# A change to a kernel

A Trainium2 kernel in Tile for eight cores. Each change is traced through the code before it is run; then its result is given, and at the end why.

## The inputs

From the reference program:

~~~python
kernel_name = 'mk_adj_resnorm_d2_adj_512_ea45e1'
~~~

The reference program's inputs, by name, type and shape, before any split over the cores:

~~~text
x: bfloat16 [3327, 512]
adj: bfloat16 [3327, 3327]
L0_gnn_W: bfloat16 [4, 512, 128]
L0_gnn_b: bfloat16 [4, 128]
L0_gnn_a_self: bfloat16 [4, 128]
L0_gnn_a_neigh: bfloat16 [4, 128]
L1_gnn_W_sa: bfloat16 [512, 512]
L1_gnn_a_sa: bfloat16 [1, 1024]
L1_gnn_W_gcnb: bfloat16 [512, 512]
L1_gnn_b_gcnb: bfloat16 [512]
L1_gnn_Wa: bfloat16 [1, 1024]
L1_gnn_ba: bfloat16 [1]
L1_gnn_Wb: bfloat16 [1, 1024]
L1_gnn_bb: bfloat16 [1]
~~~

## The kernel

This version passes the check below.

~~~python
from concourse import mybir
import concourse.bass as bass
from concourse import bass_isa
from concourse.expressions import smin
from concourse.masks import make_identity
BF = mybir.dt.bfloat16
F32 = mybir.dt.float32
ALU = mybir.AluOpType
AF = mybir.ActivationFunctionType
ET = mybir.EngineType
GROUPS = [list(range(8))]
D = 512
H = 4
NR = 416
NJ = [128, 128, 128, 32]
OFF = [0, 128, 288, 256]
POOL_SLOTS = {0, 2, 4, 6, 9, 12, 14, 17, 19, 22}
def ti(s):
    return 3 * (s % 8) + s // 8 if s < 24 else s
def input_shard_spec():
    return {}
def kernel(tc, ins, outs):
    nc = tc.nc
    with tc.manual_schedule(engines={ET.PE, ET.Activation, ET.DVE, ET.Pool, ET.SP}):
        body(tc, nc, ins, outs[0])
def body(tc, nc, ins, out):
    x, adj = ins["x"], ins["adj"]
    pid = nc.partition_id()
    q0 = pid * 128
    ra = pid * 16 + 3072
    rb = smin(pid * 16 + 3200, 3311)
    ctx = []
    def open_pool(**k):
        p = tc.tile_pool(**k)
        ctx.append(p)
        return p.__enter__()
    cst = open_pool(name="cst", bufs=1)
    pp = open_pool(name="psum", bufs=8, space=bass.MemoryType.PSUM)
    work = open_pool(name="work", bufs=2)
    ppool = open_pool(name="ppool", bufs=10)
    def bank(dt=F32):
        return pp.tile([128, 512 if dt == F32 else 1024], dt, name="bank", tag="bank")
    warm = cst.tile([128, D], BF, name="warm")
    nc.vector.memset(warm[:], 0.0)
    A3 = cst.tile([128, 3328], BF, name="A3")
    nc.vector.memset(A3[:], 0.0)
    W0 = cst.tile([128, H, 4, 128], BF, name="W0")
    nc.scalar.dma_start(out=W0[:], in_=ins["L0_gnn_W"][:, :, :].rearrange("h (p c) o -> p h c o", c=4))
    sm = cst.tile([8, 128], BF, name="sm")
    brow = cst.tile([1, 2, D], BF, name="brow")
    Xo = cst.tile([128, 4, D], BF, name="Xo")
    nc.gpsimd.memset(Xo[:, 3, :], 0.0)
    xm = x[0:3072, :].rearrange("(j q) f -> q j f", j=3)
    am = adj[0:3072, :].rearrange("(j q) f -> q j f", j=3)
    nc.sync.dma_start(out=sm[0:4, :], in_=ins["L0_gnn_a_self"][:, :])
    nc.scalar.dma_start(out=sm[4:8, :], in_=ins["L0_gnn_a_neigh"][:, :])
    nc.sync.dma_start(out=Xo[:, 0:3, :], in_=xm[bass.ds(q0, 128), :, :])
    nc.sync.dma_start(out=Xo[0:16, 3, :], in_=x[bass.ds(ra, 16), :])
    nc.sync.dma_start(out=Xo[16:32, 3, :], in_=x[bass.ds(rb, 16), :])
    Ac = [cst.tile([128, 3, 1024 if cc < 3 else 256], BF, name=f"Ac{cc}", tag=f"big{cc}") for cc in range(4)]
    def load_a(eng, cc):
        lo, w = 1024 * cc, (1024 if cc < 3 else 255)
        eng.dma_start(out=Ac[cc][:, :, 0:w], in_=am[bass.ds(q0, 128), :, lo:lo + w])
    load_a(nc.sync, 0)
    nc.sync.dma_start(out=A3[0:16, 0:3327], in_=adj[bass.ds(ra, 16), :])
    nc.sync.dma_start(out=A3[16:32, 0:3327], in_=adj[bass.ds(rb, 16), :])
    nc.scalar.dma_start(out=brow[:, 0, :], in_=ins["L0_gnn_b"][:, :].rearrange("(a h) o -> a (h o)", a=1))
    ident = cst.tile([128, 128], BF, name="ident")
    make_identity(nc, ident[:])
    ones = cst.tile([128, 128], BF, name="ones")
    nc.vector.memset(ones[:], 1.0)
    def filler(k, n=512):
        bw = bank()
        for _ in range(k):
            nc.tensor.matmul(bw[:, 0:n], lhsT=warm[:, 0:128], rhs=warm[:, 0:n], start=True, stop=True)
    filler(12)
    mhalf = cst.tile([128, 1], F32, name="mhalf")
    nc.vector.memset(mhalf[:], -0.5)
    town = cst.tile([128, 4, H], F32, name="town")
    nc.vector.memset(town[:], 0.0)
    sown = cst.tile([128, 4, H], F32, name="sown")
    nc.vector.memset(sown[:], 0.0)
    A25 = cst.tile([128, 4, 128], BF, name="A25")
    nc.gpsimd.memset(A25[:], 0.0)
    def arow(s, j):
        if s == 25:
            return A25[:, j, :]
        if j == 3:
            return A3[:, 128 * s:128 * s + 128]
        return Ac[s // 8][:, j, 128 * (s % 8):128 * (s % 8) + 128]
    aT = cst.tile([128, 8], BF, name="aT")
    b = bank(BF)
    nc.tensor.transpose(b[:, 0:8], sm[:], ident[:8, :8])
    nc.vector.tensor_copy(aT[:], b[:, 0:8])
    def wT_mm(src):
        bs = []
        for h2 in range(2):
            b = bank(BF)
            for hi in range(2):
                for c in range(4):
                    nc.tensor.transpose(b[:, 512 * hi + 128 * c:512 * hi + 128 * c + 128], src(c, 2 * h2 + hi), ident[:])
            bs.append(b)
        return bs
    def wT_ev(bs, dst, engs):
        for h2, b in enumerate(bs):
            dv = dst[:, 2 * h2:2 * h2 + 2, :].rearrange("p a b -> p (a b)")
            if engs[h2] == 0:
                nc.vector.tensor_copy(dv, b[:])
            else:
                nc.scalar.copy(dv, b[:])
    W0T = cst.tile([128, 4, D], BF, name="W0T", tag="WT")
    wT_ev(wT_mm(lambda c, h: W0[:, h, c, :]), W0T, (0, 1))
    XT = cst.tile([128, 4, NR], BF, name="XT", tag="XT")
    for c2 in range(2):
        b = bank(BF)
        bv = b[:].rearrange("p (c n) -> p c n", c=2)
        for ci in range(2):
            for j in range(4):
                nc.tensor.transpose(bv[:, ci, OFF[j]:OFF[j] + NJ[j]], Xo[:, j, (2 * c2 + ci):D:4], ident[:, :NJ[j]])
        nc.vector.tensor_copy(XT[:, 2 * c2:2 * c2 + 2, :], bv[:, :, 0:NR])
    filler(2, 384)
    b = bank()
    Wa = cst.tile([128, 4, 8], BF, name="Wa")
    bv = b[:, 0:32].rearrange("p (c k) -> p c k", c=4)
    for h in range(H):
        for c in range(4):
            nc.tensor.matmul(bv[:, c, h:8:4], lhsT=W0T[:, h, 128 * c:128 * c + 128], rhs=aT[:, h:8:4], start=True, stop=True)
    nc.vector.tensor_copy(Wa[:], bv)
    tall = cst.tile([128, 26, H], F32, name="tall")
    FA = [cst.tile([128, 8 if j < 3 else 2, 516], BF, name=f"FA{j}", tag=f"fa{j}") for j in range(4)]
    AT = cst.tile([128, 26, NR], BF, name="AT")
    abank = {}
    def build_mm(s0):
        b = bank(BF)
        bv = b[:].rearrange("p (c n) -> p c n", c=2)
        for si in range(2):
            for j in range(4):
                nc.tensor.transpose(bv[:, si, OFF[j]:OFF[j] + NJ[j]], arow(s0 + si, j), ident[:, :NJ[j]])
        abank[s0] = bv
    def build_ev(s0, eng):
        if eng == 0:
            nc.vector.tensor_copy(AT[:, s0:s0 + 2, :], abank[s0][:, :, 0:NR])
        else:
            nc.scalar.copy(AT[:, s0:s0 + 2, :], abank[s0][:, :, 0:NR])
    filler(2, 384)
    with tc.collective(replica_groups=GROUPS, shared_outs=[tall[:]] + [f[:] for f in FA], sems=5) as cc:
        sem = cc.sems
        b = bank()
        for j in range(4):
            for c in range(4):
                nc.tensor.matmul(b[:NJ[j], 8 * j:8 * j + 8], lhsT=XT[:, c, OFF[j]:OFF[j] + NJ[j]], rhs=Wa[:, c, :],
                                 start=c == 0, stop=c == 3)
        nc.vector.tensor_copy(town[:, 0:3, :], b[:, 0:24].rearrange("p (j h) -> p j h", h=8)[:, :, 4:8])
        nc.vector.tensor_copy(town[0:32, 3, :], b[0:32, 28:32])
        nc.vector.memset(Ac[1][0:1, 0, 0:2], 0.0)
        inc = cc.remote_dma_broadcast_einops(
            tall[:, 0:24, :].rearrange("p (r j) h -> p r (j h)", j=3), town[:, 0:3, :].rearrange("p j h -> p (j h)"),
            remote_sem=sem[0], repeat="R p f -> S p R f")
        inc += cc.remote_dma_broadcast_einops(tall[:, 24, :], town[0:16, 3, :], remote_sem=sem[0], repeat="R p f -> S (R p) f")
        inc += cc.remote_dma_broadcast_einops(tall[:, 25, :], town[16:32, 3, :], remote_sem=sem[0], repeat="R p f -> S (R p) f")
        nc.vector.tensor_copy(sown[:, 0:3, :], b[:, 0:24].rearrange("p (j h) -> p j h", h=8)[:, :, 0:4])
        nc.vector.tensor_copy(sown[0:32, 3, :], b[0:32, 24:28])
        wown = cst.tile([128, 4, H], F32, name="wown")
        nc.vector.tensor_scalar(wown[:], town[:], 40.0, -40.0, ALU.min, ALU.max)
        nc.scalar.activation(wown[:], wown[:], AF.Exp)
        u = cst.tile([128, H, NR], BF, name="u", tag="u")
        sB = []
        def own_s(h):
            b = bank()
            for c in range(4):
                nc.tensor.matmul(b[:, 0:NR], lhsT=Wa[:, c, h:h + 1].to_broadcast([128, 128]), rhs=XT[:, c, :], start=c == 0, stop=c == 3)
            if h < 3:
                nc.scalar.activation(u[:, h, :], b[:, 0:NR], AF.Exp, scale=0.8)
            else:
                sB.append(b)
        finc = {}
        fbank = {}
        def feats_mm(j):
            n = NJ[j]
            b = bank()
            for c in range(4):
                nc.tensor.matmul(b[:n, :], lhsT=XT[:, c, OFF[j]:OFF[j] + n], rhs=W0[:, :, c, :], start=c == 0, stop=False)
            nc.tensor.matmul(b[:n, :], lhsT=ones[0:1, 0:n], rhs=brow[:, 0, :], start=False, stop=True)
            fbank[j] = b
        def feats(j):
            n = NJ[j]
            b = fbank[j]
            f = cst.tile([128, H, 129], BF, name=f"fo{j}", tag=f"fo{j}")
            nc.vector.tensor_tensor(f[:n, :, 0:128], b[:n, :].rearrange("p (h o) -> p h o", h=H),
                                    wown[:n, j, :].unsqueeze(2).to_broadcast([n, H, 128]), ALU.mult)
            nc.vector.tensor_copy(f[:n, :, 128:129], wown[:n, j, :].unsqueeze(2))
            fs = f[:].rearrange("p h o -> p (h o)")
            if j < 3:
                finc[j] = cc.remote_dma_broadcast_einops(FA[j][:], fs, remote_sem=sem[1 + j], repeat="R p f -> S p R f")
            else:
                i0 = cc.remote_dma_broadcast_einops(FA[3][:, 0, :], fs[0:16], remote_sem=sem[4], repeat="R p f -> S (R p) f")
                i0 += cc.remote_dma_broadcast_einops(FA[3][:, 1, :], fs[16:32], remote_sem=sem[4], repeat="R p f -> S (R p) f")
                finc[3] = i0
        own_s(0)
        own_s(3)
        own_s(1)
        cc.wait_inc(sem[0], inc, acquire=[tall[:]])
        nt8 = cst.tile([128, 26, H], F32, name="nt8")
        nc.vector.tensor_scalar(nt8[:], tall[:], -0.8, None, ALU.mult)
        v = cst.tile([128, 26, H], F32, name="v")
        nc.scalar.activation(v[:], nt8[:], AF.Exp)
        own_s(2)
        build_mm(0)
        load_a(nc.sync, 1)
        build_mm(2)
        feats_mm(0)
        build_mm(4)
        feats_mm(1)
        build_mm(6)
        feats_mm(2)
        feats_mm(3)
        acc = [bank() for _ in range(4)]
        accR = bank()
        def aslice(jn, h):
            q = 4 * jn + h
            return acc[q // 3], 129 * (q % 3)
        pend = []
        done = [0, 0]
        def flush():
            for (P, f) in pend:
                for h in range(H):
                    nc.tensor.matmul(accR[32 * h:32 * h + 32, 0:129], lhsT=P[:, h, OFF[3]:OFF[3] + 32], rhs=f[:, 129 * h:129 * h + 129],
                                     start=done[1] == 0, stop=done[1] == 25, tile_position=(0, 32 * h), skip_group_check=True)
                done[1] += 1
            pend.clear()
        def mm(s, P):
            f = FA[s // 8][:, s % 8, :]
            for jn in range(3):
                for h in range(H):
                    a, o = aslice(jn, h)
                    nc.tensor.matmul(a[:, o:o + 129], lhsT=P[:, h, OFF[jn]:OFF[jn] + 128], rhs=f[:, 129 * h:129 * h + 129],
                                     start=(done[0] == 0 and o == 0), stop=done[0] == 25, skip_group_check=True)
            done[0] += 1
            pend.append((P, f))
            if done[0] in (5, 10, 15, 20, 23, 26):
                flush()
        Ps, Pts, rrs = {}, {}, {}
        due = []
        WsT = cst.tile([128, 4, D], BF, name="WsT", tag="WT")
        Wsa = cst.tile([128, 4, D], BF, name="Wsa")
        aT1 = cst.tile([128, 24], BF, name="aT1")
        V = cst.tile([128, 4, 4], BF, name="V")
        def act_r(i):
            rrs[i] = work.tile([128, NR], F32, name="rr", bufs=3)
            nc.scalar.activation(rrs[i][:], sB[0][:, 0:NR], AF.Relu, bias=tall[:, ti(i), 3:4])
        def mask(i):
            P = ppool.tile([128, H, NR], BF, name="P", tag="P")
            eng = nc.gpsimd if i in POOL_SLOTS else nc.vector
            eng.tensor_tensor(P[:], Pts.pop(i)[:], AT[:, i, :].unsqueeze(1).to_broadcast([128, H, NR]), ALU.mult)
            Ps[i] = P
            due.append((i + (4 if i in POOL_SLOTS and i < 20 else 3 if i in POOL_SLOTS else 1), i))
            due.sort()
        def step(i):
            if i % 2 == 0 and i + 8 < 26:
                build_mm(i + 8)
            Pts[i] = work.tile([128, H, NR], BF, name="Pt", tag="Pt", bufs=4)
            if i + 1 < 26:
                act_r(i + 1)
            nc.scalar.activation(Pts[i][:, 3, :], rrs.pop(i)[:], AF.Exp, scale=0.8, bias=nt8[:, ti(i), 3:4])
            if i % 2 == 1 and i >= 3 and i + 5 < 26:
                build_ev(i + 5, 0 if i in (7, 13) else 1)
            for h in range(3):
                nc.vector.tensor_scalar(Pts[i][:, h, :], u[:, h, :], v[:, ti(i), h:h + 1], None, ALU.max)
            if i > 0:
                mask(i - 1)
            if i in (1, 2, 3):
                feats(i)
            for _ in range(2):
                if i >= 5 and due and due[0][0] <= i - 1:
                    s_ = due.pop(0)[1]
                    mm(s_, Ps.pop(s_))
            if i == 20:
                wsb.append(wT_mm(lambda c, o: Wsa[:, c, 128 * o:128 * o + 128]))
            if i == 24:
                b = bank(BF)
                nc.tensor.transpose(b[:, 0:24], sm1[:], ident[:24, :24])
                nc.scalar.copy(aT1[:], b[:, 0:24])
        wsb = []
        act_r(0)
        step(0)
        build_ev(0, 0)
        feats(0)
        nc.vector.memset(Ac[2][0:1, 0, 0:2], 0.0)
        load_a(nc.sync, 2)
        load_a(nc.sync, 3)
        build_ev(2, 1)
        step(1)
        build_ev(4, 1)
        step(2)
        build_ev(6, 1)
        step(3)
        for j in range(4):
            cc.wait_inc(sem[1 + j], finc[j], acquire=[FA[j][:]])
    nc.vector.memset(Wsa[0:1, 0, 0:2], 0.0)
    nc.sync.dma_start(out=Wsa[:], in_=ins["L1_gnn_W_sa"][:, :].rearrange("(c p) f -> p c f", p=128))
    Wg = cst.tile([128, 4, D], BF, name="Wg")
    nc.sync.dma_start(out=Wg[:], in_=ins["L1_gnn_W_gcnb"][:, :].rearrange("(c p) f -> p c f", p=128))
    sm1 = cst.tile([24, 128], BF, name="sm1")
    nc.sync.dma_start(out=sm1[0:8, :], in_=ins["L1_gnn_a_sa"][:, :].rearrange("a (c p) -> (a c) p", p=128))
    nc.sync.dma_start(out=sm1[8:16, :], in_=ins["L1_gnn_Wa"][:, :].rearrange("a (c p) -> (a c) p", p=128))
    nc.sync.dma_start(out=sm1[16:24, :], in_=ins["L1_gnn_Wb"][:, :].rearrange("a (c p) -> (a c) p", p=128))
    nc.sync.dma_start(out=brow[:, 1, :], in_=ins["L1_gnn_b_gcnb"][:].rearrange("(a f) -> a f", a=1))
    bab = cst.tile([1, 2], BF, name="bab")
    nc.sync.dma_start(out=bab[:, 0:1], in_=ins["L1_gnn_ba"][:].rearrange("(a f) -> a f", a=1))
    nc.sync.dma_start(out=bab[:, 1:2], in_=ins["L1_gnn_bb"][:].rearrange("(a f) -> a f", a=1))
    flg = cst.tile([1, 1], mybir.dt.int32, name="flg")
    for i in range(4, 26):
        step(i)
        if i == 6:
            tmx = cst.tile([128, 2], F32, name="tmx")
            nc.vector.tensor_reduce(tmx[:, 0:1], tall[:].rearrange("p a b -> p (a b)"), mybir.AxisListType.X, ALU.max, apply_absolute_value=True)
            nc.vector.tensor_reduce(tmx[:, 1:2], sown[:].rearrange("p a b -> p (a b)"), mybir.AxisListType.X, ALU.max, apply_absolute_value=True)
            tmb = cst.tile([128, 2], BF, name="tmb")
            nc.vector.tensor_scalar(tmb[:], tmx[:], 40.0, None, ALU.is_gt)
        if i == 8:
            bq = bank()
            for k in range(2):
                nc.tensor.matmul(bq[0:1, 0:1], lhsT=tmb[:, k:k + 1], rhs=ones[:, 0:1], start=k == 0, stop=k == 1)
            nc.vector.tensor_copy(flg[:], bq[0:1, 0:1])
        if i == 13:
            unsafe = nc.values_load(flg[0:1, 0:1], min_val=0, max_val=256)
        if i == 23:
            tc.mark_branch_hint_location("safe")
        if i == 11:
            nc.gpsimd.tensor_copy(A25[:, 0:3, 0:112], Ac[3][:, :, 128:240])
            nc.gpsimd.tensor_copy(A25[:, 0:3, 113:128], Ac[3][:, :, 240:255])
            nc.gpsimd.tensor_copy(A25[0:32, 3, 0:112], A3[0:32, 3200:3312])
            nc.gpsimd.tensor_copy(A25[0:32, 3, 113:128], A3[0:32, 3312:3327])
    mask(25)
    wT_ev(wsb[0], WsT, (1, 1))
    for _, s in due:
        if s < 25:
            mm(s, Ps.pop(s))
    flush()
    def true_max_attention():
        sown_b = cst.tile([128, H, NR], F32, name="sown_b", tag="big0")
        top = cst.tile([128, H, NR], F32, name="top", tag="big1")
        tb = lambda q, s: q[:, ti(s), :].unsqueeze(2).to_broadcast([128, H, NR])
        b = bank()
        for h in range(H):
            for c in range(4):
                nc.tensor.matmul(b[:, 0:NR], lhsT=Wa[:, c, h:h + 1].to_broadcast([128, 128]), rhs=XT[:, c, :], start=c == 0, stop=c == 3)
            nc.scalar.copy(sown_b[:, h, :], b[:, 0:NR])
        nc.gpsimd.memset(top[:], -3e38)
        tcl = work.tile([128, 26, H], F32, name="tcl", bufs=1)
        nc.vector.tensor_scalar(tcl[:], tall[:], 40.0, -40.0, ALU.min, ALU.max)
        def rowmax(at_, t_, c_, f, st):
            z = cst.tile([128, H, NR], F32, name="fz", tag="big2")
            mk = ppool.tile([128, 2 * H, NR // 2], BF, name="fm", tag="P")[:].rearrange("p a b -> p (a b)").bitcast(F32)[:, 0:NR]
            nc.gpsimd.tensor_scalar(mk, at_, 1e10, -1e10, ALU.mult, ALU.add)
            nc.gpsimd.tensor_tensor(z[:], mk.unsqueeze(1).to_broadcast([128, H, NR]), t_, ALU.add)
            nc.vector.tensor_tensor(top[:], top[:], z[:], ALU.max)
        def every(fn, head, tail):
            head(AT[:, 24, :], tb(tall, 24), tb(tcl, 24), FA[3][:, 0, :], True)
            with tc.For_i(0, 8) as r:
                for j in range(3):
                    fn(AT[:, bass.ds(r + 8 * j, 1), :].rearrange("p a n -> p (a n)"),
                       tall[:, bass.ds(3 * r + j, 1), :].rearrange("p a h -> p (a h)").unsqueeze(2).to_broadcast([128, H, NR]),
                       tcl[:, bass.ds(3 * r + j, 1), :].rearrange("p a h -> p (a h)").unsqueeze(2).to_broadcast([128, H, NR]),
                       FA[j][:, bass.ds(r, 1), :].rearrange("p a f -> p (a f)"), False)
            tail(AT[:, 25, :], tb(tall, 25), tb(tcl, 25), FA[3][:, 1, :], False)
        every(rowmax, rowmax, rowmax)
        tmax = cst.tile([128, H, NR], F32, name="fz", tag="big2")
        nc.gpsimd.partition_all_reduce(tmax[:].rearrange("p h n -> p (h n)"), top[:].rearrange("p h n -> p (h n)"), 128, bass_isa.ReduceOp.max)
        nc.vector.tensor_tensor(top[:], tmax[:], sown_b[:], ALU.add)
        nc.vector.scalar_tensor_tensor(top[:], top[:], 0.2, top[:], ALU.mult, ALU.max)
        def weigh(at_, t_, c_, f, st, dst=None):
            z = cst.tile([128, H, NR], F32, name="fz", tag="big2")
            nc.vector.tensor_tensor(z[:], sown_b[:], t_, ALU.add)
            nc.vector.scalar_tensor_tensor(z[:], z[:], 0.2, z[:], ALU.mult, ALU.max)
            nc.vector.tensor_tensor(z[:], top[:], z[:], ALU.subtract)
            nc.scalar.activation(z[:], z[:], AF.Relu)
            nc.gpsimd.tensor_tensor(z[:], z[:], c_, ALU.add)
            P = dst if dst is not None else ppool.tile([128, H, NR], BF, name="P", tag="P")
            nc.scalar.activation(P[:], z[:], AF.Exp, scale=-1.0)
            nc.gpsimd.tensor_tensor(P[:], P[:], at_.unsqueeze(1).to_broadcast([128, H, NR]), ALU.mult)
            if dst is not None:
                return
            fc = ppool.tile([128, 2 * H, NR // 2], BF, name="fc", tag="P")[:].rearrange("p a b -> p (a b)")[:, 0:516]
            nc.scalar.copy(fc, f)
            f = fc
            for jn in range(3):
                for h in range(H):
                    a, o = aslice(jn, h)
                    nc.tensor.matmul(a[:, o:o + 129], lhsT=P[:, h, OFF[jn]:OFF[jn] + 128], rhs=f[:, 129 * h:129 * h + 129],
                                     start=(st and o == 0), stop=False, skip_group_check=True)
            for h in range(H):
                nc.tensor.matmul(accR[32 * h:32 * h + 32, 0:129], lhsT=P[:, h, OFF[3]:OFF[3] + 32], rhs=f[:, 129 * h:129 * h + 129],
                                 start=st, stop=False, tile_position=(0, 32 * h), skip_group_check=True)
        every(weigh, weigh, lambda *q: weigh(*q, dst=Ps[25]))
    with tc.If(unsafe > 0, preferred_fallthrough_block=True, label="safe"):
        true_max_attention()
    mm(25, Ps.pop(25))
    bbB = cst.tile([128, D], BF, name="bbB")
    babB = cst.tile([128, 2], F32, name="babB")
    xab = cst.tile([128, 4, 2], F32, name="xab")
    cb = bank()
    nc.tensor.matmul(cb[:, 0:D], lhsT=ones[0:1, :], rhs=brow[:, 1, :], start=True, stop=True)
    cb2 = bank()
    nc.tensor.matmul(cb2[:, 0:2], lhsT=ones[0:1, :], rhs=bab[:], start=True, stop=True)
    b = bank()
    bv = b[:, 0:8].rearrange("p (c k) -> p c k", c=4)
    for c in range(4):
        for oc in range(4):
            nc.tensor.matmul(bv[:, c, :], lhsT=WsT[:, oc, 128 * c:128 * c + 128], rhs=aT1[:, oc:8:4], start=oc == 0, stop=oc == 3)
    vbank = bv
    def ln_a(y, p, eps):
        st = work.tile([128, 6], F32, name="st")
        nc.vector.bn_stats(st[p, :], y)
        return st, y, p, eps
    def ln_b(q):
        st, y, p, eps = q
        mv = work.tile([128, 2], F32, name="mv", bufs=3)
        nc.vector.bn_aggr(mv[p, :], st[p])
        rstd = work.tile([128, 1], F32, name="rstd", bufs=3)
        ve = work.tile([128, 1], F32, name="ve")
        nc.vector.tensor_scalar(ve[p, :], mv[p, 1:2], eps, None, ALU.add)
        nc.gpsimd.tensor_tensor(rstd[p, :], ve[p, :], mhalf[p, :], ALU.pow)
        return y, p, mv, rstd
    def ln_c(q, dst):
        y, p, mv, rstd = q
        nc.vector.tensor_scalar(dst, y, mv[p, 0:1], rstd[p, :], ALU.subtract, ALU.mult)
    at = cst.tile([128, 4, D], BF, name="at")
    rzs = {}
    def norm_rz(j):
        rz = rzs[j] = work.tile([128, H], F32, name="rz", bufs=4)
        if j < 3:
            h = 0
            while h < H:
                a, o = aslice(j, h)
                k = min(H - h, 3 - o // 129)
                nc.vector.reciprocal(rz[:, h:h + k], a[:, o + 128:o + 129 * k:129])
                h += k
        else:
            nc.vector.reciprocal(rz[:, 0:1], accR[:, 128:129])
    def norm_at(j):
        rz = rzs[j]
        if j < 3:
            for h in range(H):
                a, o = aslice(j, h)
                if j == 0 and h >= 2:
                    nc.vector.tensor_scalar(at[:, j, 128 * h:128 * h + 128], a[:, o:o + 128], rz[:, h:h + 1], 0.0, ALU.mult, ALU.max)
                else:
                    nc.scalar.activation(at[:, j, 128 * h:128 * h + 128], a[:, o:o + 128], AF.Relu, scale=rz[:, h:h + 1])
        else:
            for h in range(H):
                nc.scalar.activation(at[0:32, 3, 128 * h:128 * h + 128], accR[32 * h:32 * h + 32, 0:128], AF.Relu,
                                     scale=rz[32 * h:32 * h + 32, 0:1])
    x1 = cst.tile([128, 4, D], BF, name="x1")
    nc.gpsimd.memset(x1[:, 3, :], 0.0)
    x1T = cst.tile([128, 4, NR], BF, name="x1T", tag="XT")
    XA = [cst.tile([128, 8 if j < 3 else 2, D], BF, name=f"XA{j}", tag=f"big{j}") for j in range(4)]
    HA = [cst.tile([128, 8 if j < 3 else 2, D], BF, name=f"HA{j}", tag=f"fa{j}") for j in range(4)]
    sro = cst.tile([128, 4], F32, name="sro")
    nc.gpsimd.memset(sro[:], 0.0)
    sra = cst.tile([128, 26], F32, name="sra")
    nsr = cst.tile([128, 26], F32, name="nsr")
    esr = cst.tile([128, 26], F32, name="esr")
    slB = cst.tile([128, NR], F32, name="slB", tag="sB")
    esl = cst.tile([128, NR], BF, name="esl")
    e1s = {}
    def e_act(g):
        s0, ns = 4 * g, min(4, 26 - 4 * g)
        e1s[g] = work.tile([128, H, NR], BF, name="E1", tag="Pt", bufs=4)
        for k in range(ns):
            t_ = ti(s0 + k)
            nc.scalar.activation(e1s[g][:, k, :], slB[:], AF.Exp, scale=-1.0, bias=nsr[:, t_:t_ + 1])
    with tc.collective(replica_groups=GROUPS, shared_outs=[sra[:]] + [t[:] for t in XA + HA], sems=8) as cc:
        sem = cc.sems
        xinc = {}
        def send_x(j, k=0):
            if j == 0:
                cs = slice(256 * k, 256 * k + 256)
                xinc[0, k] = cc.remote_dma_broadcast_einops(XA[0][:, :, cs], x1[:, 0, cs], remote_sem=sem[1 + 4 * k], repeat="R p f -> S p R f")
            elif j < 3:
                xinc[j] = cc.remote_dma_broadcast_einops(XA[j][:], x1[:, j, :], remote_sem=sem[1 + j], repeat="R p f -> S p R f")
            else:
                i0 = cc.remote_dma_broadcast_einops(XA[3][:, 0, :], x1[0:16, 3, :], remote_sem=sem[4], repeat="R p f -> S (R p) f")
                i0 += cc.remote_dma_broadcast_einops(XA[3][:, 1, :], x1[16:32, 3, :], remote_sem=sem[4], repeat="R p f -> S (R p) f")
                xinc[3] = i0
        bsr = bank()
        ys = {}
        def y_add(j):
            n = NJ[j]
            ys[j] = work.tile([128, D], BF, name="y", bufs=3)
            nc.vector.tensor_tensor(ys[j][:n, :], at[:n, j, :], Xo[:n, j, :], ALU.add)
        def bn(j):
            ys[j] = ln_a(ys[j][:NJ[j], :], slice(0, NJ[j]), 1e-5)
        def ag(j):
            ys[j] = ln_b(ys[j])
        def x_fin(j):
            n = NJ[j]
            ln_c(ys.pop(j), x1[:n, j, :])
            if j == 0:
                send_x(0, 0)
                send_x(0, 1)
            elif j == 1:
                send_x(1)
        def x_t(j):
            n = NJ[j]
            b = bank(BF)
            bv = b[:, 0:512].rearrange("p (c n) -> p c n", c=4)
            for c in range(4):
                nc.tensor.transpose(bv[:, c, 0:n], x1[:, j, 128 * c:128 * c + 128], ident[:, :n])
            nc.scalar.copy(x1T[:, :, OFF[j]:OFF[j] + n], bv[:, :, 0:n])
        hown, hbank, hinc = {}, {}, {}
        def h_mm(j):
            n = NJ[j]
            hbank[j] = bank()
            for c in range(4):
                if j == 3:
                    for q in range(4):
                        nc.tensor.matmul(hbank[3][32 * q:32 * q + 32, 0:128], lhsT=x1T[:, c, OFF[3]:OFF[3] + 32], rhs=Wsa[:, c, 128 * q:128 * q + 128],
                                         start=c == 0, stop=c == 3, tile_position=(0, 32 * q), skip_group_check=True)
                    continue
                nc.tensor.matmul(hbank[j][:n, :], lhsT=x1T[:, c, OFF[j]:OFF[j] + n], rhs=Wsa[:, c, :], start=c == 0, stop=c == 3)
        def h_ev(j):
            n = NJ[j]
            hown[j] = cst.tile([128, D], BF, name=f"ho{j}", tag=f"fo{j}")
            if j < 3:
                nc.scalar.copy(hown[j][:], hbank[j][:])
            else:
                for q in range(4):
                    nc.scalar.copy(hown[3][0:32, 128 * q:128 * q + 128], hbank[3][32 * q:32 * q + 32, 0:128])
        def send_h(j):
            if j < 3:
                hinc[j] = cc.remote_dma_broadcast_einops(HA[j][:], hown[j][:], remote_sem=sem[6 + j // 2], repeat="R p f -> S p R f")
            else:
                i0 = cc.remote_dma_broadcast_einops(HA[3][:, 0, :], hown[3][0:16, :], remote_sem=sem[7], repeat="R p f -> S (R p) f")
                i0 += cc.remote_dma_broadcast_einops(HA[3][:, 1, :], hown[3][16:32, :], remote_sem=sem[7], repeat="R p f -> S (R p) f")
                hinc[j] = i0
        def sr_mm(j):
            n = NJ[j]
            for c in range(4):
                nc.tensor.matmul(bsr[:n, 4 * j:4 * j + 3], lhsT=x1T[:, c, OFF[j]:OFF[j] + n], rhs=V[:, c, 1:4], start=c == 0, stop=c == 3)
        norm_rz(0)
        norm_at(0)
        norm_rz(1)
        norm_at(1)
        y_add(0)
        bn(0)
        ag(0)
        norm_rz(2)
        norm_at(2)
        norm_rz(3)
        norm_at(3)
        nc.scalar.copy(V[:, :, 0:2], vbank)
        nc.scalar.copy(V[:, :, 2:4], aT1[:].rearrange("p (k i) -> p i k", i=8)[:, 4:8, 1:3])
        nc.scalar.copy(bbB[:], cb[:, 0:D])
        nc.scalar.copy(babB[:], cb2[:, 0:2])
        filler(4)
        y_add(1)
        x_fin(0)
        bn(1)
        y_add(2)
        ag(1)
        x_t(0)
        filler(3)
        bn(2)
        x_fin(1)
        y_add(3)
        ag(2)
        x_t(1)
        sr_mm(0)
        filler(1)
        h_mm(0)
        bn(3)
        x_fin(2)
        ag(3)
        x_t(2)
        h_ev(0)
        sr_mm(1)
        h_mm(1)
        x_fin(3)
        x_t(3)
        h_ev(1)
        sr_mm(2)
        sr_mm(3)
        for k in range(2):
            cc.wait_inc(sem[1 + 4 * k], xinc[0, k], acquire=[XA[0][:, :, 256 * k:256 * k + 256]])
        accT = [bank() for _ in range(4)]
        def a_half(half):
            for s in range(8):
                for c in (2 * half, 2 * half + 1):
                    nc.tensor.matmul(accT[c][:, 0:NR], lhsT=XA[0][:, s, 128 * c:128 * c + 128], rhs=AT[:, s, :], start=s == 0, stop=False)
        nc.vector.tensor_copy(sro[:, 0:3], bsr[:, 0:12:4])
        nc.vector.tensor_copy(sro[0:32, 3:4], bsr[0:32, 12:13])
        bsv = bsr[:, 0:16].rearrange("p (j k) -> p j k", k=4)
        nc.vector.tensor_tensor(xab[:, 0:3, :], bsv[:, 0:3, 1:3], babB[:].unsqueeze(1).to_broadcast([128, 3, 2]), ALU.add)
        nc.vector.tensor_tensor(xab[0:32, 3, :], bsv[0:32, 3, 1:3], babB[0:32, :], ALU.add)
        inc = cc.remote_dma_broadcast_einops(sra[:, 0:24].rearrange("p (r j) -> p r j", j=3), sro[:, 0:3], remote_sem=sem[0], repeat="R p f -> S p R f")
        inc += cc.remote_dma_broadcast_einops(sra[:, 24:25], sro[0:16, 3:4], remote_sem=sem[0], repeat="R p f -> S (R p) f")
        inc += cc.remote_dma_broadcast_einops(sra[:, 25:26], sro[16:32, 3:4], remote_sem=sem[0], repeat="R p f -> S (R p) f")
        send_x(2)
        send_x(3)
        b = bank()
        for c in range(4):
            nc.tensor.matmul(b[:, 0:NR], lhsT=V[:, c, 0:1].to_broadcast([128, 128]), rhs=x1T[:, c, :], start=c == 0, stop=c == 3)
        a_half(0)
        h_mm(2)
        h_mm(3)
        nc.scalar.activation(esl[:], b[:, 0:NR], AF.Exp, scale=-0.01)
        nc.vector.tensor_copy(slB[:], b[:, 0:NR])
        cc.wait_inc(sem[0], inc, acquire=[sra[:]])
        nc.vector.tensor_scalar(nsr[:], sra[:], -1.0, None, ALU.mult)
        nc.scalar.activation(esr[:], sra[:], AF.Exp, scale=-0.01)
        e_act(0)
        e_act(1)
        h_ev(2)
        h_ev(3)
        for j in range(4):
            send_h(j)
        for j in range(1, 4):
            cc.wait_inc(sem[1 + j], xinc[j], acquire=[XA[j][:]])
        for k in range(2):
            cc.wait_inc(sem[6 + k], hinc[2 * k] + hinc[2 * k + 1], acquire=[HA[2 * k][:], HA[2 * k + 1][:]])
    x1d = cst.tile([128, 4, D], BF, name="x1d")
    esum = cst.tile([128, NR], F32, name="esum")
    CH = ((0, 288, (0, 1, 3)), (288, NR, (2,)))
    es, eqs = [], []
    def e_dve(g):
        s0, ns = 4 * g, min(4, 26 - 4 * g)
        E1 = e1s.pop(g)
        Eq = ppool.tile([128, H, NR], BF, name="Eq", tag="P")
        E2 = work.tile([128, H, NR], BF, name="E2", tag="Pt", bufs=4)
        for k in range(ns):
            t_ = ti(s0 + k)
            nc.vector.tensor_scalar(E2[:, k, :], esl[:], esr[:, t_:t_ + 1], None, ALU.mult)
        nc.vector.tensor_tensor(E1[:, 0:ns, :], E1[:, 0:ns, :], E2[:, 0:ns, :], ALU.min)
        nc.vector.tensor_tensor(Eq[:, 0:ns, :], E1[:, 0:ns, :], AT[:, s0:s0 + ns, :], ALU.mult)
        eqs.append(Eq)
        for k in range(ns):
            es.append(Eq[:, k, :])
            if s0 + k == 1:
                nc.gpsimd.tensor_tensor(esum[:], es[0], es[1], ALU.add)
            elif 1 < s0 + k < 16:
                nc.gpsimd.tensor_tensor(esum[:], esum[:], Eq[:, k, :], ALU.add)
    def xcol(s, c):
        return XA[s // 8][:, s % 8, 128 * c:128 * c + 128]
    tsT = cst.tile([128, 4, NR], BF, name="tsT", tag="u")
    ab = cst.tile([128, 4, 2], F32, name="ab")
    gb = cst.tile([128, 4, D], BF, name="gb")
    rden = cst.tile([128, 4], F32, name="rden")
    gbk = {}
    def gates_mm(j):
        n = NJ[j]
        ns = slice(OFF[j], OFF[j] + n)
        b = bank()
        for c in range(4):
            nc.tensor.matmul(b[:n, 0:2], lhsT=tsT[:, c, ns], rhs=aT1[:, 8 + c:24:8], start=c == 0, stop=c == 3)
        g = bank()
        for c in range(4):
            if j < 3:
                nc.tensor.matmul(g[:n, :], lhsT=tsT[:, c, ns], rhs=Wg[:, c, :], start=c == 0, stop=c == 3)
            else:
                for q in range(4):
                    nc.tensor.matmul(g[32 * q:32 * q + 32, 0:128], lhsT=tsT[:, c, ns], rhs=Wg[:, c, 128 * q:128 * q + 128],
                                     start=c == 0, stop=c == 3, tile_position=(0, 32 * q), skip_group_check=True)
        gbk[j] = b, g
    gts = {}
    def gates_ev1(j):
        n = NJ[j]
        b, g = gbk.pop(j)
        nc.vector.tensor_tensor(ab[:n, j, :], b[:n, 0:2], xab[:n, j, :], ALU.add)
        nc.scalar.activation(ab[:n, j, :], ab[:n, j, :], AF.Tanh, scale=0.5)
        gt = gts[j] = work.tile([128, D], F32, name="gt", bufs=1)
        if j < 3:
            nc.vector.tensor_tensor(gt[:n, :], g[:n, :], bbB[:n, :], ALU.add)
        else:
            for q in range(4):
                nc.vector.tensor_tensor(gt[0:32, 128 * q:128 * q + 128], g[32 * q:32 * q + 32, 0:128],
                                        bbB[32 * q:32 * q + 32, 128 * q:128 * q + 128], ALU.add)
    def gates_ev2(j):
        n = NJ[j]
        nc.vector.tensor_scalar(ab[:n, j, :], ab[:n, j, :], 0.5, 0.5, ALU.mult, ALU.add)
        nc.scalar.activation(gb[:n, j, :], gts[j][:n, :], AF.Copy, scale=ab[:n, j, 1:2])
    sp, spb = {}, {}
    spool = cst.tile([128, 12, 256], BF, name="spool", tag="A3")
    def split_prep(w):
        j, k = w
        r = slice(64 * k, 64 * k + 64)
        q = sp[w] = {}
        q["xab"] = cst.tile([128, 2], F32, name=f"sxab{j}{k}")
        q["x"] = spool[:, 6 * j + 3 * k - 6, :]
        q["ab"] = cst.tile([128, 2], F32, name=f"sab{j}{k}")
        q["gb"] = spool[:, 6 * j + 3 * k - 5, :]
        q["rd"] = cst.tile([128, 1], F32, name=f"srd{j}{k}")
        for t in range(2):
            p = slice(64 * t, 64 * t + 64)
            nc.scalar.copy(q["xab"][p, :], xab[r, j, :])
            nc.scalar.mul(q["x"][p], x1[r, j, 256 * t:256 * t + 256], 2.0)
    def split_tiles(w, fn):
        o = OFF[w[0]] + 64 * w[1]
        for t in range(2):
            fn(slice(o, o + 64), slice(64 * t, 64 * t + 64), slice(256 * t, 256 * t + 256), (0, 64 * t))
    def split_gates_mm(w):
        q = sp[w]
        j, k = w
        if k == 0:
            spb[j] = bank(), bank()
        b, g = spb[j]
        q["b"], q["d"], q["g"] = b[:, 8 * k:8 * k + 2], b[:, 8 * k + 4:8 * k + 5], g[:, 256 * k:256 * k + 256]
        for c in range(4):
            split_tiles(w, lambda ns, p, f, tp: nc.tensor.matmul(q["b"][p, 0:2], lhsT=tsT[:, c, ns], rhs=aT1[:, 8 + c:24:8], start=c == 0, stop=c == 3,
                                                                 tile_position=tp, skip_group_check=True))
        for c in range(4):
            split_tiles(w, lambda ns, p, f, tp: nc.tensor.matmul(q["g"][p], lhsT=tsT[:, c, ns], rhs=Wg[:, c, f], start=c == 0, stop=c == 3,
                                                                 tile_position=tp, skip_group_check=True))
        split_tiles(w, lambda ns, p, f, tp: nc.tensor.matmul(q["d"][p, 0:1], lhsT=esb[:, ns], rhs=ones[:, 0:1], start=True, stop=True,
                                                             tile_position=tp, skip_group_check=True))
    def split_gates_ev1(w):
        q = sp[w]
        nc.vector.tensor_tensor(q["ab"][:], q["b"], q["xab"][:], ALU.add)
        nc.scalar.activation(q["ab"][:], q["ab"][:], AF.Tanh, scale=0.5)
        gt = gts[w] = work.tile([128, D], F32, name="gt", bufs=1)
        nc.vector.tensor_tensor(gt[:, 0:256], q["g"], bbS[:], ALU.add)
        nc.vector.tensor_scalar(q["rd"][:], q["d"], 1e-5, None, ALU.add)
        nc.vector.reciprocal(q["rd"][:], q["rd"][:])
    def split_gates_ev2(w):
        q = sp[w]
        nc.vector.tensor_scalar(q["ab"][:], q["ab"][:], 0.5, 0.5, ALU.mult, ALU.add)
        nc.scalar.activation(q["gb"], gts[w][:, 0:256], AF.Copy, scale=q["ab"][:, 1:2])
        nc.vector.tensor_tensor(q["rd"][:], q["rd"][:], q["ab"][:, 0:1], ALU.mult)
    def split_e_mm(w):
        q = sp[w]
        q["e"] = bank()
        for s in range(26):
            h = HA[s // 8][:, s % 8, :]
            split_tiles(w, lambda ns, p, f, tp: nc.tensor.matmul(q["e"][p, 0:256], lhsT=es[s][:, ns], rhs=h[:, f], start=s == 0, stop=s == 25,
                                                                 tile_position=tp, skip_group_check=True))
    def split_z(w):
        q = sp[w]
        z = work.tile([128, D], F32, name="z")
        sg = q["sg"] = work.tile([128, D], BF, name="sg")
        nc.vector.scalar_tensor_tensor(z[:, 0:256], q["e"][:, 0:256], q["rd"][:], q["gb"], ALU.mult, ALU.add)
        nc.scalar.activation(sg[:, 0:256], z[:, 0:256], AF.Tanh, scale=0.5)
    def split_y(w):
        q = sp[w]
        y = work.tile([128, D], BF, name="y", bufs=3)
        st = work.tile([128, 2, 6], F32, name="st2")
        nc.vector.tensor_tensor(y[:, 0:256], q["sg"][:, 0:256], q["x"], ALU.add)
        nc.vector.bn_stats(st[:, 0, :], y[:, 0:256])
        nc.vector.tensor_copy(st[0:64, 1, :], st[64:128, 0, :])
        nc.vector.tensor_copy(st[64:128, 1, :], st[0:64, 0, :])
        q["ln"] = ln_b((st, y[:, 0:256], slice(0, 128), 4e-5))
    def split_o(w):
        q = sp[w]
        q["o"] = spool[:, 6 * w[0] + 3 * w[1] - 4, :]
        ln_c(q["ln"], q["o"])
    def rda(j):
        n = NJ[j]
        nc.vector.tensor_tensor(rden[:n, j:j + 1], rden[:n, j:j + 1], ab[:n, j, 0:1], ALU.mult)
    def den(j):
        n = NJ[j]
        b = bank()
        nc.tensor.matmul(b[:n, 0:1], lhsT=esb[:, OFF[j]:OFF[j] + n], rhs=ones[:, 0:1], start=True, stop=True)
        nc.vector.tensor_scalar(rden[:n, j:j + 1], b[:n, 0:1], 1e-5, None, ALU.add)
        nc.vector.reciprocal(rden[:n, j:j + 1], rden[:n, j:j + 1])
    bbS = cst.tile([128, 256], BF, name="bbS")
    accE = {}
    zs, lns = {}, {}
    def e_mm(j, slots):
        if j not in accE:
            accE[j] = bank()
        for s in slots:
            h = HA[s // 8][:, s % 8, :]
            if j < 3:
                nc.tensor.matmul(accE[j][:], lhsT=es[s][:, OFF[j]:OFF[j] + 128], rhs=h, start=s == 0, stop=s == 25)
            else:
                for q in range(4):
                    nc.tensor.matmul(accE[3][32 * q:32 * q + 32, 0:128], lhsT=es[s][:, OFF[3]:OFF[3] + 32], rhs=h[:, 128 * q:128 * q + 128],
                                     start=s == 0, stop=s == 25, tile_position=(0, 32 * q), skip_group_check=True)
    def o_z(j):
        n = NJ[j]
        z = work.tile([128, D], F32, name="z")
        src = accE[j]
        if j == 3:
            src = work.tile([128, D], F32, name="z")
            for q in range(4):
                nc.scalar.copy(src[0:32, 128 * q:128 * q + 128], accE[3][32 * q:32 * q + 32, 0:128])
        sg = work.tile([128, D], BF, name="sg")
        for cs in (slice(0, 256), slice(256, D)):
            nc.vector.scalar_tensor_tensor(z[:n, cs], src[:n, cs], rden[:n, j:j + 1], gb[:n, j, cs], ALU.mult, ALU.add)
            nc.scalar.activation(sg[:n, cs], z[:n, cs], AF.Tanh, scale=0.5)
        zs[j] = sg
    def o_y(j):
        n = NJ[j]
        y = work.tile([128, D], BF, name="y", bufs=3)
        st = work.tile([128, 2, 6], F32, name="st2")
        for k, cs in enumerate((slice(0, 256), slice(256, D))):
            nc.vector.tensor_tensor(y[:n, cs], zs[j][:n, cs], x1d[:n, j, cs], ALU.add)
            nc.vector.bn_stats(st[:n, k, :], y[:n, cs])
        lns[j] = ln_b((st, y[:n, :], slice(0, n), 4e-5))
    oxt = {}
    def o_c(j):
        oxt[j] = cst.tile([128, D], BF, name=f"ox{j}", tag=f"fo{j}")
        ln_c(lns[j], oxt[j][:NJ[j], :])
    def evac(dst, lo, hi, accs, engs):
        for c in range(4):
            if engs[c] == 0:
                nc.vector.tensor_copy(dst[:, c, lo:hi], accs[c][:, 0:hi - lo])
            else:
                nc.scalar.copy(dst[:, c, lo:hi], accs[c][:, 0:hi - lo])
    a_half(1)
    for s in range(8, 26):
        for c in range(4):
            nc.tensor.matmul(accT[c][:, 0:NR], lhsT=xcol(s, c), rhs=AT[:, s, :], start=False, stop=s == 25)
    for g in range(7):
        if 0 < g < 6:
            e_act(g + 1)
        e_dve(g)
    nc.scalar.mul(x1d[:, 0:2, :], x1[:, 0:2, :], 2.0)
    nc.scalar.mul(x1d[0:32, 3, :], x1[0:32, 3, :], 2.0)
    for k in range(2):
        nc.scalar.copy(bbS[64 * k:64 * k + 64, :], bbB[64 * k:64 * k + 64, 256 * k:256 * k + 256])
        split_prep((2, k))
    evac(tsT, 0, NR, accT, (1, 1, 1, 1))
    e4 = work.tile([128, H, NR], BF, name="e4", tag="Pt", bufs=4)
    nc.vector.tensor_tensor(e4[:], eqs[4][:], eqs[5][:], ALU.add)
    nc.vector.tensor_tensor(e4[:, 0:2, :], e4[:, 0:2, :], e4[:, 2:4, :], ALU.add)
    nc.vector.tensor_tensor(e4[:, 0:2, :], e4[:, 0:2, :], eqs[6][:, 0:2, :], ALU.add)
    nc.vector.tensor_tensor(e4[:, 0, :], e4[:, 0, :], e4[:, 1, :], ALU.add)
    esb = cst.tile([128, NR], BF, name="esb")
    nc.vector.tensor_tensor(esb[:], e4[:, 0, :], esum[:], ALU.add)
    OA = [cst.tile([128, 8 if j < 3 else 2, D], BF, name=f"OA{j}", tag=f"big{j}") for j in range(4)]
    OS = [OA[j][:].rearrange("p a f -> p (a f)").rearrange("p (k a f) -> p k a f", k=2, f=256) for j in (1, 2)]
    om = out[0:3072, :].rearrange("(j r p) f -> j p r f", r=8, j=3, p=128)
    with tc.collective(replica_groups=GROUPS, shared_outs=[t[:] for t in OA], sems=6) as cc:
        sem = cc.sems
        def send_o(j):
            o = oxt[j]
            if j == 1:
                for k in range(2):
                    p = slice(64 * k, 64 * k + 64)
                    i0 = cc.remote_dma_broadcast_einops(OA[1][p], o[p], remote_sem=sem[1 + k], repeat="R p f -> S p R f")
                    cc.wait_inc(sem[1 + k], i0, acquire=[OA[1][p]])
                    nc.sync.dma_start(out=om[1][p], in_=OA[1][p])
            elif j == 0:
                i0 = cc.remote_dma_broadcast_einops(OA[0][:], o[:], remote_sem=sem[0], repeat="R p f -> S p R f")
                cc.wait_inc(sem[0], i0, acquire=[OA[0][:]])
                nc.sync.dma_start(out=om[0], in_=OA[0][:])
            else:
                i0 = cc.remote_dma_broadcast_einops(OA[3][:, 0, :], o[0:16], remote_sem=sem[5], repeat="R p f -> S (R p) f")
                i0 += cc.remote_dma_broadcast_einops(OA[3][:, 1, :], o[16:32], remote_sem=sem[5], repeat="R p f -> S (R p) f")
                cc.wait_inc(sem[5], i0, acquire=[OA[3][:]])
                nc.sync.dma_start(out=out[3072:3200, :], in_=OA[3][:, 0, :])
                nc.sync.dma_start(out=out[3200:3312, :], in_=OA[3][0:112, 1, :])
                nc.sync.dma_start(out=out[3312:3327, :], in_=OA[3][113:128, 1, :])
        def send_split(w):
            j, k = w
            sm_ = sem[2 * j - 1 + k]
            oa = OS[j - 1][:, k]
            i0 = cc.remote_dma_broadcast_einops(oa, sp[w]["o"], remote_sem=sm_, repeat="R p f -> S p R f")
            cc.wait_inc(sm_, i0, acquire=[oa])
            for t in range(2):
                nc.sync.dma_start(out=om[j][64 * k:64 * k + 64, :, 256 * t:256 * t + 256], in_=oa[64 * t:64 * t + 64])
        e_mm(3, range(26))
        gates_mm(3)
        gates_mm(0)
        gates_ev1(3)
        gates_ev2(3)
        for j in (3, 0, 1):
            den(j)
        rda(3)
        o_z(3)
        e_mm(0, range(26))
        o_y(3)
        gates_ev1(0)
        o_c(3)
        send_o(3)
        gates_ev2(0)
        gates_mm(1)
        rda(0)
        o_z(0)
        e_mm(1, range(26))
        o_y(0)
        gates_ev1(1)
        o_c(0)
        send_o(0)
        gates_ev2(1)
        rda(1)
        split_gates_mm((2, 0))
        split_gates_mm((2, 1))
        o_z(1)
        o_y(1)
        split_gates_ev1((2, 0))
        o_c(1)
        send_o(1)
        split_gates_ev2((2, 0))
        split_e_mm((2, 0))
        split_gates_ev1((2, 1))
        split_z((2, 0))
        split_gates_ev2((2, 1))
        split_e_mm((2, 1))
        split_y((2, 0))
        split_o((2, 0))
        send_split((2, 0))
        split_z((2, 1))
        split_y((2, 1))
        split_o((2, 1))
        send_split((2, 1))
    for p in reversed(ctx):
        p.__exit__(None, None, None)
~~~

## The check

Each version is built for the chip and then run in the instruction-level simulator with its race detector on. The run must end, and the outputs must be finite and agree with the reference within bounds. A version can fail by a data race, a semaphore race, a deadlock, NaN or inf, wrong values, a read of memory that it has not written, or a refusal by the build. The simulator fills memory that was never written with NaN and refuses most reads of bytes that still belong to an earlier tile. Tile gives a tile its slot at its first write; tiles of one tag take their slots in the order in which the code first writes them, while other ready work may be reordered; a deadlock over slots is found when the kernel is built.

## Change 1, to the kernel above

~~~diff
--- before.py
+++ after.py
@@ -250,8 +250,13 @@
             nc.scalar.activation(rrs[i][:], sB[0][:, 0:NR], AF.Relu, bias=tall[:, ti(i), 3:4])
         def mask(i):
             P = ppool.tile([128, H, NR], BF, name="P", tag="P")
-            eng = nc.gpsimd if i in POOL_SLOTS else nc.vector
-            eng.tensor_tensor(P[:], Pts.pop(i)[:], AT[:, i, :].unsqueeze(1).to_broadcast([128, H, NR]), ALU.mult)
+            Pt, Am = Pts.pop(i), AT[:, i, :].unsqueeze(1)
+            if i >= 24:
+                nc.gpsimd.tensor_tensor(P[:, 3, :], Pt[:, 3, :], AT[:, i, :], ALU.mult)
+                nc.vector.tensor_tensor(P[:, 0:3, :], Pt[:, 0:3, :], Am.to_broadcast([128, 3, NR]), ALU.mult)
+            else:
+                eng = nc.gpsimd if i in POOL_SLOTS else nc.vector
+                eng.tensor_tensor(P[:], Pt[:], Am.to_broadcast([128, H, NR]), ALU.mult)
             Ps[i] = P
             due.append((i + (4 if i in POOL_SLOTS and i < 20 else 3 if i in POOL_SLOTS else 1), i))
             due.sort()
@@ -334,6 +339,8 @@
     mask(25)
     wT_ev(wsb[0], WsT, (1, 1))
     for _, s in due:
+        if s == 24:
+            flush()
         if s < 25:
             mm(s, Ps.pop(s))
     flush()
@@ -576,18 +583,18 @@
         h_ev(0)
         sr_mm(1)
         h_mm(1)
+        for k in range(2):
+            cc.wait_inc(sem[1 + 4 * k], xinc[0, k], acquire=[XA[0][:, :, 256 * k:256 * k + 256]])
+        accT = [bank() for _ in range(4)]
+        def a_half(half, slots):
+            for s in slots:
+                for c in (2 * half, 2 * half + 1):
+                    nc.tensor.matmul(accT[c][:, 0:NR], lhsT=XA[0][:, s, 128 * c:128 * c + 128], rhs=AT[:, s, :], start=s == 0, stop=False)
         x_fin(3)
         x_t(3)
         h_ev(1)
         sr_mm(2)
         sr_mm(3)
-        for k in range(2):
-            cc.wait_inc(sem[1 + 4 * k], xinc[0, k], acquire=[XA[0][:, :, 256 * k:256 * k + 256]])
-        accT = [bank() for _ in range(4)]
-        def a_half(half):
-            for s in range(8):
-                for c in (2 * half, 2 * half + 1):
-                    nc.tensor.matmul(accT[c][:, 0:NR], lhsT=XA[0][:, s, 128 * c:128 * c + 128], rhs=AT[:, s, :], start=s == 0, stop=False)
         nc.vector.tensor_copy(sro[:, 0:3], bsr[:, 0:12:4])
         nc.vector.tensor_copy(sro[0:32, 3:4], bsr[0:32, 12:13])
         bsv = bsr[:, 0:16].rearrange("p (j k) -> p j k", k=4)
@@ -601,7 +608,7 @@
         b = bank()
         for c in range(4):
             nc.tensor.matmul(b[:, 0:NR], lhsT=V[:, c, 0:1].to_broadcast([128, 128]), rhs=x1T[:, c, :], start=c == 0, stop=c == 3)
-        a_half(0)
+        a_half(0, range(2, 8))
         h_mm(2)
         h_mm(3)
         nc.scalar.activation(esl[:], b[:, 0:NR], AF.Exp, scale=-0.01)
@@ -806,7 +813,7 @@
                 nc.vector.tensor_copy(dst[:, c, lo:hi], accs[c][:, 0:hi - lo])
             else:
                 nc.scalar.copy(dst[:, c, lo:hi], accs[c][:, 0:hi - lo])
-    a_half(1)
+    a_half(1, range(8))
     for s in range(8, 26):
         for c in range(4):
             nc.tensor.matmul(accT[c][:, 0:NR], lhsT=xcol(s, c), rhs=AT[:, s, :], start=False, stop=s == 25)
~~~

### Trace

1. The hunks in order.
 - `mask`: for `i >= 24` the product into `P` (tag "P", ppool) splits. Pool takes head 3, DVE takes heads 0 to 2.
 - Tail loop over `due`: an extra `flush()` before slot 24. It touches `pend`, `done[1]` and the bank of `accR`.
 - Collective 2: the waits on `sem[1]` and `sem[5]`, the `accT` tiles (tag "bank") and `a_half` move ahead of `x_fin(3)`. `a_half` gains a `slots` argument.
 - The call `a_half(0)` becomes `a_half(0, range(2, 8))`, on `accT[0]` and `accT[1]`.
 - The call `a_half(1)` becomes `a_half(1, range(8))`, on `accT[2]` and `accT[3]`.

2. `mask`, shapes. `Pt[:, 3, :]` is [128, 416], `AT[:, i, :]` is [128, 416] and `P[:, 3, :]` is [128, 416], so the Pool operands agree. On DVE `Pt[:, 0:3, :]` is [128, 3, 416] and `Am` broadcasts from [128, 1, 416] to [128, 3, 416]. All are bf16 in SBUF, so Pool meets no PSUM operand. The two writes cover heads 3 and 0 to 2, which are disjoint and together give four heads. Is `Pts.pop(i)` still called exactly once? Yes, it is taken before the branch. For i = 0 to 23 the old instruction remains.

3. Who orders those writes against the matmuls? `Pt` head 3 comes from ScalarE (`AF.Exp`) and heads 0 to 2 from DVE. Both lie before `mask(i)` in code, since `mask(24)` runs in `step(25)` and `mask(25)` after the loop. `mm(24)` and `mm(25)` read both parts of `P`, and Tile derives a dependency on each writer. AT slots 24 and 25 are evacuated by `build_ev(24, ...)`, issued at i = 19 (odd, 19 + 5 = 24 < 26). So the read has a writer, and the step closes.

4. The extra `flush()`. `flush` adds to `done[1]` once per pending entry, with `start=done[1] == 0` and `stop=done[1] == 25`. By the time slot 24 is reached, earlier flushes at `done[0]` = 5, 10, 15, 20 and 23 have run. Suppose `done[0]` is 24 when slot 24 comes up: the new `flush()` empties the entry beyond 23, `mm(24)` makes `done[0]` 25 with one pending entry, and the closing `flush()` sends it. Then `mm(25, ...)` makes `done[0]` 26 and flushes, so the last entry has `done[1]` = 25 and stops. If `pend` is empty at the new call, the loop does nothing. Each entry is sent once. `due` is iterated and not altered there, because `mm` and `flush` do not touch it. No fault.

5. Does the pool of ten "P" tiles suffer? The order of first writes of tag "P" is the same, P24 then P25. The early flush can only move the last read of some P tiles forward. No new cycle.

6. The moved waits. `xinc[0, k]` is set by `send_x(0, 0)` and `send_x(0, 1)` inside `x_fin(0)`, which is issued well before `h_mm(1)`. So both names exist at the new place. The semaphores `sem[1]` and `sem[5]` receive only these two transfers: j = 1 uses `sem[2]`, j = 2 uses `sem[3]`, j = 3 uses `sem[4]`, and the `hinc` transfers use 6 and 7. Can a core wait for something that its peer sends only after the peer's own wait? Every core sends `x1[:, 0, ...]` before its wait, and the sends need only `x1[:, 0]`. No cycle. No count changes.

7. The moved `accT = [bank() for _ in range(4)]`. The call takes no slot; the slot comes at the first write. No line between the new and the old place writes `accT`, so the sequence of first writes in tag "bank" is the same: `x_t(3)`, then the `slB` tile `b`, then `accT[0]`, `accT[1]`, `h_mm(2)`, `h_mm(3)`, with `accT[2]` and `accT[3]` after the collective. No new deadlock over banks.

8. `a_half(0, range(2, 8))` by hand. The body is `nc.tensor.matmul(accT[c][:, 0:NR], ..., rhs=AT[:, s, :], start=s == 0, stop=False)` with c = 0 and 1.
 - First trip: s = 2, c = 0, `start` False. Then s = 2, c = 1, `start` False.
 - Middle trip: s = 5, `start` False.
 - Last trip: s = 7, `start` False.

 So twelve matmuls are issued and none starts a group. Is there another call with slots 0 and 1 for half 0? The hunk between the definition and this call has `x_fin(3)`, `x_t(3)`, `h_ev(1)`, `sr_mm(2)` and `sr_mm(3)` and no `a_half`. The hunk header, 18 lines before and 18 after, agrees with seven lines removed and seven added. The only other call is `a_half(1, range(8))`, which names c = 2 and 3. The later loop `for s in range(8, 26)` uses `start=False`. So no `start=True` ever reaches `accT[0]` or `accT[1]`, and the terms s = 0 and s = 1 are never added for c = 0 and 1.

9. What does the first matmul, s = 2, meet in the bank? The Trainium skill's page on PSUM says that a matmul without the first flag adds where the written bit is set and overwrites where it is clear, and that nothing but a later first matmul clears the bits. All eight slots of tag "bank" have been used many times before this point (`warm` fillers, `acc`, `hbank`, `x_t`). A slot last filled by a matmul group such as `filler`, `h_mm` or `acc` has bits set on its columns, so the s = 2 matmul reads the earlier tile's sums as its addend. That is a read of bytes belonging to an earlier tile, by a tile that has not written them.

10. Could the slot instead have clear bits? The same page says that a bf16 transpose clears the bank's bits and that in tests it did not set the bit on its own outputs. If the slot last held an `x_t` tile, the s = 2 matmul could overwrite on a chip, and the damage there would be only the two missing terms. Then, on a chip, `tsT[:, 0:2, :]` lacks the contribution of 256 rows, `gates_mm` reads it, and the output is finite but wrong. Which slot `accT[0]` and `accT[1]` take depends on release order, which is not printed. Several matmul tiles are released nearby (`cb`, `cb2`, the V tile, `hbank[0]`, `acc`), so at least one of the two columns probably meets set bits.

11. `a_half(1, range(8))`: s = 0 has `start` True for c = 2 and 3, and s = 1 to 7 accumulate. The loop from 8 to 25 finishes with `stop=s == 25`. Sound, and equal to the earlier call.

12. Weighing. The mask split, the flush and the moved waits all hold. The lost slots 0 and 1 of half 0 are certain on every schedule: `accT[0]` and `accT[1]` begin by accumulating into a reused bank. The first consequence in time is that accumulation onto bytes of the bank's earlier tile, which the simulator refuses as a read. If the bits happened to be clear in both banks, wrong finite values would follow on a chip. A pass is not plausible. The forecast is a stale read first, with wrong values as the second possibility.

Verdict before the run: it reads memory that it has not written, or goes out of bounds (chance of passing: 2 in 100).

### Result

The version read memory that it had not written, or went out of bounds.

~~~text
concourse.bass_interp.WorkerFailure: Worker process crashed during simulation: 2 (exit code 1), 4 (exit code 1), 6 (exit code 1)
Worker 2 raised RuntimeError: Attempt to read data for psum tensor bank_1576 (id: 54) accessed memory that's potentially conflicting with
- bank_1541 (line 42, id: 50)
(The other workers' errors are in this exception's `raised`, and on stderr.)
~~~

## Trying a fix

Step 8 found it: no call covers slots 0 and 1 of half 0. The refused read, `bank_1576` over `bank_1541` (line 42), is likely step 9's first `s = 2` accumulation. The repair must supply both slots, slot 0 before `range(2, 8)`; directly after the moved definition keeps the early start.

~~~diff
--- before.py
+++ after.py
@@ -591,4 +591,5 @@
                 for c in (2 * half, 2 * half + 1):
                     nc.tensor.matmul(accT[c][:, 0:NR], lhsT=XA[0][:, s, 128 * c:128 * c + 128], rhs=AT[:, s, :], start=s == 0, stop=False)
+        a_half(0, range(2))
         x_fin(3)
         x_t(3)
~~~

Slot 0 now starts `accT[0]` and `accT[1]` with `start=True`, slot 1 adds, and the later call adds 2 to 7, so all 26 terms enter. Both banks are now taken before `x_t(3)`. Live at `h_mm(3)` are at most `bsr`, `hbank[1]`, two `accT`, `b`, `hbank[2]` and `hbank[3]`, seven; the transpose tile has been copied out before `b` is written. TensorE waits for `XA[0]` earlier, but every core sends that part beforehand. A fault elsewhere that the crash hid is the remaining risk. Chance of passing: 92 in 100.

The patched version passed the check.

The pass confirms that the two missing slots were the fault and that the earlier bank order builds; the patched version was not run on a chip. The patch cures the fault, adds no `cc.wait_inc` and gives up no part of the change. Only slot 0 has to be issued before `range(2, 8)`; slot 1 could be added at any later point before the group ends. The call could also stand directly before `a_half(0, range(2, 8))`, at the cost of the early start. No run tested the `mask`, `flush()` or moved-wait hunks alone.

## Why change 1 failed

`start=s == 0` ties the start of each group to one slot, so the call that contains slot 0 must come first into each bank. Before the change `for s in range(8)` guaranteed that.

The sums would be wrong on a chip too. By the code, slots 0 and 1 of `XA[0]` never enter `accT[0]` and `accT[1]`. By the Trainium skill's page on PSUM, a matmul without the first flag adds where the bit is set and raises no error, so stale sums could also enter (not run).

The trace in hindsight. The forecast was right. Step 8 decided it, and step 9 carried it to the read of another tile's bytes.

Step 7 holds for the failing version, where the first writes in tag "bank" come in the same order as before. The patched version does change that order: `accT[0]` and `accT[1]` now come ahead of the tile of `x_t(3)` and the `b` tile, and the build accepts it. Step 9 is too wide where it says that nothing but a later first matmul clears the bits; a bf16 transpose clears them too, as step 10 says.

Step 10 rested on an unknown slot history; the message settles that at least one bank was read while its bytes still counted as an earlier tile's. Step 4 supposed a `done[0]` of 24, and the code gives it: `due` still holds slots 22, 24 and 25 when the tail loop starts, so `mm(22)` brings the count to 24.

To carry over. When an accumulation loop whose start flag is tied to one index is split into ranges, check for each bank that the calls together cover every index once and that the starting index is issued first.
